# A change to a kernel

A Trainium2 kernel in raw Bass. Each change is traced through the code before it is run; then its result is given, and at the end why.

## The inputs

From the reference program:

~~~python
kernel_name = 'mk_conv_preact_d4_conv_nhwc64_99d737'
~~~

The reference program's inputs, by name, type and shape:

~~~text
x: float32 [4, 128, 64, 64]
L0_conv_W_in: float32 [256, 64]
L0_conv_conv_w: float32 [128, 4]
L0_conv_conv_b: float32 [128]
L0_conv_W_x: float32 [36, 128]
L0_conv_W_dt: float32 [128, 4]
L0_conv_b_dt: float32 [128]
L0_conv_A_log: float32 [128, 16]
L0_conv_Dp: float32 [128]
L0_conv_W_out: float32 [64, 128]
L1_conv_W_in: float32 [256, 64]
L1_conv_conv_w: float32 [128, 4]
L1_conv_conv_b: float32 [128]
L1_conv_W_x: float32 [36, 128]
L1_conv_W_dt: float32 [128, 4]
L1_conv_b_dt: float32 [128]
L1_conv_A_log: float32 [128, 16]
L1_conv_Dp: float32 [128]
L1_conv_W_out: float32 [64, 128]
L2_conv_conv_w: float32 [16, 128]
L2_conv_W1: float32 [3456, 3456]
L2_conv_b1: float32 [3456]
L2_conv_W2: float32 [3456, 3328]
L2_conv_b2: float32 [3328]
L2_conv_out_w: float32 [128, 13]
~~~

## The kernel

This version passes the check below. Parts that the changes do not touch are left out, as marked.

~~~python
import concourse.bass as bass
from concourse import mybir
from contextlib import ExitStack
fp32 = mybir.dt.float32
fp32r = mybir.dt.float32r
fp16 = mybir.dt.float16
bf16 = mybir.dt.bfloat16
ALU = mybir.AluOpType
ACT = mybir.ActivationFunctionType
AX = mybir.AxisListType
EXP_LN_TABLES = "natural_log_exp_and_others"
P = 128
B, T, N, F = 4, 128, 64, 64
PIX = N * F
G = F // 2
# ... lines 16 to 18 left out
TAPS = 4
BANK = 512
def wait(eng, sem, value):
    if isinstance(value, int) and value <= 0:
        return
    eng.wait_ge(sem, value)
class Memory:
    def __init__(self, nc, tag):
        self.nc, self.tag, self.stack = nc, tag, ExitStack()
    def __enter__(self):
        self.stack.__enter__()
        return self
    def __exit__(self, *e):
        return self.stack.__exit__(*e)
    def sb(self, name, shape, dt=fp32):
        return self.stack.enter_context(self.nc.sbuf_tensor(f"{self.tag}_{name}", shape, dt))
    def ps(self, name, shape, dt=fp32):
        return self.stack.enter_context(self.nc.psum_tensor(f"{self.tag}_{name}", shape, dt))
class Semaphores:
    def __init__(self, nc):
        self.nc, self.stack, self.taken = nc, ExitStack(), []
    def __call__(self, name):
        self.taken.append(self.stack.enter_context(self.nc.semaphore(name)))
# ... lines 42 to 48 left out
            def _(sp):
                for s in self.taken:
                    sp.sem_clear(s)
# ... lines 52 to 108 left out
            def _(pe):
                pe.wait_ge(s_chain, 1)
                nc.tensor.matmul(mean_ps[:, 0:B * G], C["mean_of_pairs"][:, :], pair_sum[:, :],
                                 start=True, stop=True).then_inc(s_mean, 1)
                pe.wait_ge(s_chain, 6)
                nc.tensor.matmul(var_ps[:, 0:B * G], C["mean_of_sums"][:, :], spread[:, :],
                                 start=True, stop=True).then_inc(s_var, 1)
            @block.scalar
            def _(act):
                act.wait_ge(s_chain, 7)
                nc.scalar.activation(root[:, :], var[:, :], ACT.Sqrt).then_inc(s_root, 1)
def mamba_weights(nc, sem, tag, W, C, M):
    with Memory(nc, tag + "w") as m:
# ... lines 122 to 142 left out
        with nc.Block() as block:
            @block.sync
            def _(sp):
                col = lambda a: a.rearrange("(p o) -> p o", o=1)
                sp.dma_start(w_in[:, :, :], W["W_in"].rearrange("(h p) f -> p h f", p=P)).then_inc(s_load, 16)
                sp.dma_start(cw[:, :], W["conv_w"]).then_inc(s_load, 16)
                sp.dma_start(wx[:, :], W["W_x"]).then_inc(s_load, 16)
                sp.dma_start(wdt[:, :], W["W_dt"]).then_inc(s_load, 16)
                sp.dma_start(wout[:, :], W["W_out"]).then_inc(s_load, 16)
                sp.dma_start(dp[:, :], col(W["Dp"])).then_inc(s_load, 16)
                sp.dma_start(M["conv_b"][:, :], col(W["conv_b"])).then_inc(s_load, 16)
                sp.dma_start(M["b_dt"][:, :], col(W["b_dt"])).then_inc(s_load, 16)
                sp.dma_start(M["A"][:, :], W["A_log"]).then_inc(s_load, 16)
            @block.scalar
            def _(act):
                act.wait_ge(s_load, 9 * 16)
                nc.scalar.activation(M["A"][:, :], M["A"][:, :], ACT.Exp).then_inc(s_exp, 1)
            @block.vector
            def _(dve):
                dve.wait_ge(s_load, 9 * 16)
                for k in range(TAPS):
                    back = TAPS - 1 - k
# ... lines 165 to 198 left out
def mamba_norm(nc, sem, tag, scale_g, bias_g, C, scale_c, bias_c):
    with Memory(nc, tag + "n") as m:
        rows = m.sb("rows", [1, 2, B, 2, F])
# ... lines 202 to 206 left out
            def _(dve):
                for k, src in enumerate((scale_g, bias_g)):
                    for copy in range(2):
                        for e in range(2):
                            nc.vector.tensor_copy(
                                rows[0:1, k, :, copy, :].rearrange("p b (g e) -> p b g e", e=2)[:, :, :, e],
                                src[0:1, :].rearrange("p (b g) -> p b g", b=B)).then_inc(s_rows, 1)
                dve.wait_ge(s_cols, 2 * B)
                for k, dst in enumerate((scale_c, bias_c)):
                    nc.vector.tensor_copy(dst[:, :].rearrange("p (b c) -> p b c", b=B),
                                          cols[:, k * B:(k + 1) * B].unsqueeze(2).to_broadcast([P, B, CHUNKS // B]))
            @block.tensor
            def _(pe):
                pe.wait_ge(s_rows, 8)
                for k in range(2):
                    for b in range(B):
                        nc.tensor.matmul(cols[:, k * B + b:k * B + b + 1],
                                         rows[0:1, k, b, :, :].rearrange("p c f -> p (c f)"),
                                         C["one"][0:1, 0:1], start=True, stop=True).then_inc(s_cols, 1)
CHUNK_N = 8
CHUNKS = B * N // CHUNK_N
COLS = CHUNK_N * F
# ... lines 229 to 236 left out
def mamba_layer(nc, sem, tag, X, C, M, scale_c, bias_c):
    c_dram = nc.dram_tensor(f"{tag}_c_rows", (2, S, TOK), fp32, kind="Internal").ap()
    with Memory(nc, tag) as m:
# ... lines 240 to 261 left out
        s_edge = sem(f"{tag}_edges_cleared")
# ... lines 263 to 294 left out
        s_x = sem(f"{tag}_x_updated")
        def half(h):
            return slice(h * HALF, (h + 1) * HALF)
        def load_xs(sp, n):
            wait(sp, s_turn, n)
            src = X[:, bass.ds(n * COLS, COLS)].rearrange("p (n f) -> p n f", f=F)
# ... lines 301 to 311 left out
        def pe_prep(pe, n, par, k):
# ... lines 313 to 320 left out
            if k in (1, 2):
# ... lines 322 to 324 left out
                src = xt[:, half(h)].rearrange("p (j t) -> p j t", t=T)
                dst = prep_ps[:, half(h)].rearrange("p (j t) -> p j t", t=T)
                for pair in range(2):
                    back = 2 * pair
# ... lines 329 to 426 left out
        def act_unit(act, c, par, s):
# ... lines 428 to 434 left out
            nc.scalar.activation(seq(decay[:, s % DECAYS, :]), seq(dt[:, par, :]), ACT.Exp,
                                 scale=M["A"][:, s:s + 1]).then_inc(s_decay, 1)
# ... lines 437 to 480 left out
        def pool_prep(pool, n, par, k):
# ... lines 482 to 490 left out
            if k == 13:
# ... lines 492 to 494 left out
                nc.gpsimd.tensor_tensor(dtu[:, par, :], dt[:, par, :], u[:, :], ALU.mult).then_inc(s_dtu, 1)
        def pool_product(pool, c, par, s):
# ... lines 497 to 499 left out
            nc.gpsimd.tensor_tensor(state[:, s % STATES, :], state[:, s % STATES, :], c_row[:, s % C_ROWS, :],
                                    ALU.mult).then_inc(s_hc, 1)
# ... lines 502 to 552 left out
        with nc.Block() as block:
            @block.sync
            def _(sp):
                sp.wait_ge(s_edge, 1)
                load_xs(sp, 0)
                load_xs(sp, 1)
                write_c(sp, 0, 0)
                for c in range(CHUNKS):
                    for k in range(S):
                        sp_unit(sp, c, c % 2, k, c < LAST)
                sp.wait_ge(s_xs, 32 * CHUNKS)
                sp.wait_ge(s_cw, 16 * CHUNKS)
                for i in range(C_ROWS):
                    sp.wait_ge(s_crow[i], 16 * CHUNKS * S // C_ROWS)
            @block.tensor
            def _(pe):
                for k in range(S):
                    pe_prep(pe, 0, 0, k)
                run(pe, pe_unit)
                for s in range(S - LAG, S):
                    pe_sum(pe, LAST, LAST % 2, s)
                pe_out(pe, LAST, False)
            @block.scalar
            def _(act):
                act.preload_act_table_set(EXP_LN_TABLES)
                for k in range(S):
                    act_prep(act, 0, 0, k)
                run(act, act_both)
            @block.vector
            def _(dve):
                for k in range(S):
                    dve_prep(dve, 0, 0, k)
                run(dve, dve_unit)
                dve_gate(dve, LAST, LAST % 2)
                dve_add(dve, LAST)
            @block.gpsimd
            def _(pool):
                nc.gpsimd.memset(xs[0:1, :, 1, :], 0.0).then_inc(s_edge, 1)
                nc.gpsimd.memset(zero[:, :], 0.0).then_inc(s_edge, 1)
                for slot in range(DECAYS):
                    nc.gpsimd.memset(decay[:, slot, :].rearrange("p (q t) -> p q t", t=T)[:, :, 0:1],
                                     0.0).then_inc(s_zero, 1)
                for k in range(S):
                    pool_prep(pool, 0, 0, k)
                run(pool, pool_unit)
                pool_product(pool, LAST, LAST % 2, S - 1)
GRID = 4
SIDE = N // GRID
L = SIDE * SIDE
ROWS = GRID * GRID * B
TOP = L // 10
OC = P // 10 + 1
HID = TOP * P + L
KT = HID // P
# ... lines 607 to 609 left out
ROWS_PER_BANK = 16
PAIRS_OF_PARTS = ((0, 0), (0, 1), (0, 2), (1, 0), (1, 1), (2, 0))
TERMS = len(PAIRS_OF_PARTS)
def top_blocks(nc, sem, tag, X, C, W, scale_g, bias_g):
    rec_dram = nc.dram_tensor(f"{tag}_rec", (3, 2, ROWS, WCOLS), bf16, kind="Internal").ap()
    with Memory(nc, tag) as m:
# ... lines 616 to 632 left out
        with Memory(nc, tag + "a") as a:
            xn = a.sb("xn", [P, B * PIX])
            shared = a.sb("shared", [P, HID])
            small = a.sb("small", [P, 3 * P])
# ... lines 637 to 641 left out
            keep = a.sb("keep", [ROWS, L])
# ... lines 643 to 659 left out
            s_load = sem(f"{tag}_small_loaded")
# ... lines 661 to 668 left out
            s_step = sem(f"{tag}_choice_step")
# ... lines 670 to 674 left out
            with nc.Block() as block:
                @block.sync
                def _(sp):
                    sp.dma_start(conv_w, W["conv_w"]).then_inc(s_load, 16)
                    sp.dma_start(out_w, W["out_w"]).then_inc(s_load, 16)
                    for i in range(WSLOTS):
                        load_tile(sp, i)
                @block.gpsimd
                def _(pool):
                    nc.gpsimd.memset(shift, 0.0).then_inc(s_clear, 1)
                @block.scalar
                def _(act):
                    act.preload_act_table_set(EXP_LN_TABLES)
                    act.wait_ge(s_score, 1)
                    nc.scalar.activation(ex[:, :], score_ps[0:ROWS, 0:L], ACT.Exp,
                                         accum_out=total[:, 0:1]).then_inc(s_exp, 1)
                    for i in range(0, ROWS // 2, 2):
                        act.wait_ge(s_xt, i + 1)
                        wait(act, s_feat, i - 1)
                        nc.scalar.activation(xt[:, i % 2 * 2:i % 2 * 2 + 2, :, :].rearrange("p a b c -> p (a b c)"),
                                             xt_ps[i % 2][:, :], ACT.Copy).then_inc(s_xtc[0], 1)
                @block.vector
                def _(dve):
                    n_step = [0]
                    def step(ins):
                        n_step[0] += 1
                        ins.then_inc(s_step, 1)
                        dve.wait_ge(s_step, n_step[0])
# ... lines 703 to 705 left out
                    nc.vector.tensor_tensor(out_left[:, :], out_w, out_bf[:, 0, :], ALU.subtract).then_inc(s_parts, 1)
# ... lines 707 to 709 left out
                    nc.vector.tensor_tensor(out_bf[:, 2, :], out_left[:, :], out_bf[:, 1, :], ALU.subtract).then_inc(s_parts, 1)
# ... lines 711 to 713 left out
                    for e in range(2):
                        for k, src in enumerate((scale_g, bias_g)):
                            nc.vector.tensor_copy(per_col[:, k, :].rearrange("p (g e) -> p g e", e=2)[:, :, e],
                                                  src[:, :]).then_inc(s_mul, 1)
# ... lines 718 to 726 left out
                    for n in range(B):
                        for i in range(GRID):
                            nc.vector.tensor_tensor(xn_v[:, i, n], x_v[:, i, n], col(0, n), ALU.mult).then_inc(s_mul, 1)
                    for n in range(B):
                        for i in range(GRID):
                            dve.wait_ge(s_mul, 4 + n * GRID + i + 1)
                            nc.vector.tensor_tensor(xn_v[:, i, n], xn_v[:, i, n], col(1, n), ALU.add).then_inc(s_xn, 1)
# ... lines 734 to 736 left out
                    src = prob[:, :]
                    for k in range(4):
                        step(nc.vector.max(best[:, k, :], src))
                        if k < 3:
                            step(nc.vector.match_replace(out=left[:, k % 2, :], in_to_replace=best[:, k, :],
                                                         in_values=src, imm_value=-1.0))
                            src = left[:, k % 2, :]
                    edge = best[:, (TOP - 1) // 8, (TOP - 1) % 8:(TOP - 1) % 8 + 1]
# ... lines 745 to 758 left out
                    nc.vector.tensor_tensor(keep[:, :], keep[:, :], prob[:, :], ALU.add).then_inc(s_pick, 1)
# ... lines 760 to 767 left out
                    for h in range(2):
# ... lines 769 to 771 left out
                        nc.vector.tensor_tensor(
                            picker[:, h, :, :], picker[:, h, :, :],
                            feat[:, KT - 2 + h, :].unsqueeze(2).to_broadcast([P, ROWS, TOP]), ALU.mult).then_inc(s_pick, 1)
# ... lines 775 to 780 left out
                    for q in range(4):
                        rows = slice(q * ROWS_PER_BANK, (q + 1) * ROWS_PER_BANK)
# ... lines 783 to 785 left out
                def _(pe):
# ... lines 787 to 817 left out
                    for i in range(ROWS // 2):
# ... lines 819 to 821 left out
                        for rr in range(2):
                            r = 2 * i + rr
                            q, at = divmod(r, ROWS_PER_BANK)
# ... lines 825 to 829 left out
        with Memory(nc, tag + "b") as b_:
# ... lines 831 to 847 left out
            s_kept = sem(f"{tag}_rec_written")
# ... lines 849 to 858 left out
            with nc.Block() as block:
                @block.sync
                def _(sp):
                    sp.dma_start(b1[:, :], W["b1"].rearrange("(o n) -> o n", o=1)).then_inc(s_bias, 16)
                    sp.dma_start(b2[:, :], W["b2"].rearrange("(o n) -> o n", o=1)).then_inc(s_bias, 16)
                    for i in range(WSLOTS, len(tiles)):
                        load_tile(sp, i)
                    for part, ready in ((0, s_high), (1, s_mid), (2, s_low)):
                        sp.wait_ge(ready, len(pieces(OUT)))
                        for c, width in ((0, WCOLS), (1, OUT - WCOLS)):
                            sp.dma_start(rec_dram[part, c, :, 0:width],
                                         rec[part][c * ROWS:(c + 1) * ROWS, 0:width]).then_inc(s_kept, 16)
                    sp.wait_ge(s_kept, 6 * 16)
                @block.tensor
                def _(pe):
# ... lines 874 to 894 left out
                    for j in range(16):
                        pe.wait_ge(s_relu, ready[j])
                        rows = P if 16 + j < KT else ROWS
# ... lines 898 to 905 left out
                def _(act):
                    act.wait_ge(s_used, 2 * KT)
                    for i, lo, hi, n in pieces(HID):
                        nc.scalar.activation(hidden[0:n, i * BANK + lo:i * BANK + hi], acc[i][0:n, lo:hi],
                                             ACT.Relu).then_inc(s_relu, 1)
                    act.wait_ge(s_used, 4 * KT)
                    for i, lo, hi, n in pieces(OUT):
                        nc.scalar.activation(rec[0][0:n, i * BANK + lo:i * BANK + hi], acc[i][0:n, lo:hi],
                                             ACT.Copy).then_inc(s_high, 1)
                    for x, (i, lo, hi, n) in enumerate(pieces(OUT)):
                        act.wait_ge(s_left, x + 1)
                        at = slice(i * BANK + lo, i * BANK + hi)
                        nc.scalar.activation(rec[1][0:n, at], rec_left[0:n, at], ACT.Copy).then_inc(s_mid, 1)
                @block.vector
                def _(dve):
# ... lines 921 to 928 left out
                    for x, (i, lo, hi, n) in enumerate(pieces(OUT)):
                        dve.wait_ge(s_high, max(y for y, piece in enumerate(pieces(OUT)) if piece[0] == i) + 1)
                        at = slice(i * BANK + lo, i * BANK + hi)
                        nc.vector.tensor_tensor(rec_left[0:n, at], acc[i][0:n, lo:hi], rec[0][0:n, at],
                                                ALU.subtract).then_inc(s_left, 1)
                    for x, (i, lo, hi, n) in enumerate(pieces(OUT)):
                        dve.wait_ge(s_left, x + 1)
                        dve.wait_ge(s_mid, x + 1)
                        at = slice(i * BANK + lo, i * BANK + hi)
                        nc.vector.tensor_tensor(rec[2][0:n, at], rec_left[0:n, at], rec[1][0:n, at],
                                                ALU.subtract).then_inc(s_low, 1)
        with Memory(nc, tag + "c") as c_:
# ... lines 941 to 945 left out
            with nc.Block() as block:
                @block.sync
                def _(sp):
                    for term, (copy, _) in enumerate(PAIRS_OF_PARTS):
                        for c, n in ((0, WCOLS // L), (1, OC - WCOLS // L)):
                            first = term * OC + c * (WCOLS // L)
                            sp.dma_start(grid[first:first + n, :].rearrange("o (r l) -> o r l", l=L),
                                         rec_dram[copy, c, :, 0:n * L].rearrange("r (o l) -> o r l", l=L)).then_inc(s_grid, 16)
                @block.tensor
                def _(pe):
                    pe.wait_ge(s_grid, 2 * TERMS * 16)
                    for i in range(ROWS // 2):
                        wait(pe, s_add, i - 7)
                        nc.tensor.matmul(acc[i % 8][:, :], out_wt[:, :], grid[:, i * BANK:(i + 1) * BANK],
                                         start=True, stop=True).then_inc(s_o, 1)
                @block.vector
                def _(dve):
                    Xv = X[:, :].rearrange("p (n h w) -> p n h w", n=B, h=N)
                    for i in range(ROWS // 2):
                        g, n = divmod(2 * i, B)
                        gi, gj = divmod(g, GRID)
                        dve.wait_ge(s_o, i + 1)
                        at = Xv[:, n:n + 2, gi * SIDE:(gi + 1) * SIDE, gj * SIDE:(gj + 1) * SIDE]
                        nc.vector.tensor_tensor(
                            at, at, acc[i % 8][:, :].rearrange("p (n h w) -> p n h w", n=2, h=SIDE), ALU.add).then_inc(s_add, 1)
# ... lines 971 to 999 stand in the diff
        quad = m.sb("quad", [P, N // 2 * G])
        four = m.sb("four", [P, N // 2 * G // 2])
        s_step = sem(f"{tag}_average_step")
        with nc.Block() as block:
            @block.vector
            def _(dve):
                n_step = [0]
                def step(ins):
                    n_step[0] += 1
                    ins.then_inc(s_step, 1)
                    dve.wait_ge(s_step, n_step[0])
                for b in range(B):
                    xv = X[:, b * PIX:(b + 1) * PIX].rearrange("p (q e) -> p q e", e=2)
                    rows = pair[:, :].rearrange("p (y e g) -> p y e g", e=2, g=G)
# ... lines 1014 to 1016 left out
                    per = lambda t: t[:, b * G:(b + 1) * G].unsqueeze(1).to_broadcast([P, N // 2, G])
                    step(nc.vector.tensor_tensor(pair[:, :], xv[:, :, 0], xv[:, :, 1], ALU.add))
                    step(nc.vector.tensor_tensor(qv, rows[:, :, 0, :], rows[:, :, 1, :], ALU.add))
                    step(nc.vector.scalar_tensor_tensor(qv, qv, 0.25, per(scale_g), ALU.mult, ALU.mult))
                    step(nc.vector.tensor_tensor(ov, qv, per(bias_g), ALU.add))
# ... lines 1022 to 1024 left out
                    step(nc.vector.tensor_tensor(four[:, :], o2[:, :, 0], o2[:, :, 1], ALU.add))
                    step(nc.vector.tensor_tensor(o4, f[:, :, 0, :], f[:, :, 1, :], ALU.add))
                    step(nc.vector.tensor_scalar(o4, o4, 0.25, None, ALU.mult))
def attention(nc, sem, tag, C, n, small, full, small_out):
    W = min(BANK, n)
    NB = n // W
    MT = n // P
    QT = n // P
    PARTS = min(2, NB)
    KEYS = n // PARTS
    PMT = KEYS // P
    EXPW = min(2 * BANK, KEYS)
    EXN = n // EXPW
    SLOTS = min(4, 2 * NB)
    G4 = MT // NB
    V = 2 * P + 16
# ... lines 1041 to 1048 stand in the diff
        s_sb = m.sb("s_sb", [P, 2, n])
        eh = m.sb("eh", [P, PARTS, KEYS], fp16)
        el = m.sb("el", [P, PARTS, KEYS], fp16)
        et = m.sb("et", [P, 2, 2 * PARTS, PMT, P], fp16)
        tile_max = m.sb("tile_max", [P, 2, NB])
        row_max = m.sb("row_max", [P, 1])
        shift = m.sb("shift", [P, 2])
        inv = m.sb("inv", [P, 2])
        low = m.sb("low", [P, 2, P])
        out = m.sb("out", [P, 2, P])
        s_ps = [m.ps(f"s_ps{i}", [P, BANK]) for i in range(SLOTS)]
        o_ps = [m.ps(f"o_ps{i}", [P, BANK]) for i in range(2)]
        t_ps = m.ps("t_ps", [P, BANK])
# ... lines 1062 to 1067 left out
        s_s = sem(f"{tag}_scores")
        s_copy = sem(f"{tag}_scores_copied")
        s_rmax = sem(f"{tag}_row_max")
        s_neg = sem(f"{tag}_shift_ready")
        s_eh = sem(f"{tag}_exp_high")
        s_e = sem(f"{tag}_exp_ready")
        s_el = sem(f"{tag}_exp_low")
        s_et = [sem(f"{tag}_exp_turned{i}") for i in range(2 * PARTS)]
        s_pv = sem(f"{tag}_values_added")
        s_inv = sem(f"{tag}_denominator_inverse")
        s_low = sem(f"{tag}_low_values_scaled")
# ... lines 1079 to 1084 stand in the diff
            count = b * BLOCKS + blk
            if b >= 2:
                wait(dve, s_s, (b - 1) * QT * NB)
                for part in range(PARTS):
                    wait(dve, s_vt[part], 32 * (b - 1))
            if full:
                rows = W // F
                src = X[:, b * PIX + blk * W:b * PIX + (blk + 1) * W].rearrange("p (h g e) -> p h g e", h=rows, e=2)
                x = xn[:, :]
                dst = x.rearrange("p (h g e) -> p h g e", h=rows, e=2)
                per = lambda t: t[:, b * G:(b + 1) * G].unsqueeze(1).unsqueeze(3).to_broadcast([P, rows, G, 2])
                wait(dve, s_xl, count)
                nc.vector.tensor_tensor(dst, src, per(scale_g), ALU.mult).then_inc(s_mul, 1)
                dve.wait_ge(s_mul, count + 1)
                nc.vector.tensor_tensor(dst, dst, per(bias_g), ALU.add).then_inc(s_xn, 1)
                dve.wait_ge(s_xn, count + 1)
            else:
                x = small[:, b, cols]
            nc.vector.tensor_copy(xh[:, b % 2, cols], x).then_inc(s_xh, 1)
            dve.wait_ge(s_xh, count + 1)
            nc.vector.tensor_tensor(xl[:, b % 2, cols], x, xh[:, b % 2, cols], ALU.subtract).then_inc(s_xl, 1)
# ... lines 1106 to 1109 left out
        def pe_scores(pe, b, i, par, kb):
            r = b * QT + i
            step = r * NB + kb
            if kb == 0:
                wait(pe, s_xl, (b + 1) * BLOCKS)
            wait(pe, s_copy, step + 1 - SLOTS)
            mine = bass.ds(i * P, P)
            keys = slice(kb * W, (kb + 1) * W)
# ... lines 1118 to 1121 left out
        def pe_values(pe, b, i, par, kb):
            r = b * QT + i
            for mt in range(kb * G4, (kb + 1) * G4):
                part, j = mt // PMT, mt % PMT
# ... lines 1126 to 1129 left out
                if j == 0:
                    wait(pe, s_vt[part], 32 * (b + 1))
# ... lines 1132 to 1144 left out
        def pe_turn(pe, b, i, par):
            r = b * QT + i
            wait(pe, s_out, r + 1)
            wait(pe, s_x, r)
            nc.tensor.transpose(t_ps[:, 0:P], out[:, par, :], C["ident"][:, :]).then_inc(s_ot, 1)
        def act_exp(act, b, i, par, j):
            r = b * QT + i
            part, off = j * EXPW // KEYS, j * EXPW % KEYS
            if j == 0:
                wait(act, s_neg, r + 1)
            if off == 0 and not is_first(b, i, 0):
                wait(act, s_et[(1 - par) * PARTS + part], turned_before(r, par))
            src = s_sb[:, par, j * EXPW:(j + 1) * EXPW]
            nc.scalar.activation(eh[:, part, off:off + EXPW], src, ACT.Exp, bias=shift[:, par:par + 1]).then_inc(s_eh, 1)
            nc.scalar.activation(src, src, ACT.Exp, bias=shift[:, par:par + 1]).then_inc(s_e, 1)
        def act_low(act, b, i, par):
# ... lines 1161 to 1163 left out
            nc.scalar.activation(low[:, par, :], o_ps[par][:, 0:P], ACT.Copy, scale=inv[:, par:par + 1]).then_inc(s_low, 1)
        def pool_low(pool, b, i, par, j):
            r = b * QT + i
            part, off = j * EXPW // KEYS, j * EXPW % KEYS
            wait(pool, s_eh, r * EXN + j + 1)
            wait(pool, s_e, r * EXN + j + 1)
            if off == 0 and not is_first(b, i, 0):
                wait(pool, s_et[(1 - par) * PARTS + part], turned_before(r, par))
            nc.gpsimd.tensor_tensor(el[:, part, off:off + EXPW], s_sb[:, par, j * EXPW:(j + 1) * EXPW],
                                    eh[:, part, off:off + EXPW], ALU.subtract).then_inc(s_el, 1)
        def dve_scores(dve, b, i, par, kb):
            r = b * QT + i
            wait(dve, s_s, r * NB + kb + 1)
            if not is_first(b, i, 1):
                wait(dve, s_el, (r - 2) * EXN + kb * W // EXPW + 1)
            nc.vector.tensor_scalar(s_sb[:, par, kb * W:(kb + 1) * W], s_ps[(par * NB + kb) % SLOTS][:, 0:W], 0.0, None,
                                    ALU.add, ALU.max, accum_out=tile_max[:, par, kb:kb + 1]).then_inc(s_copy, 1)
        def dve_shift(dve, b, i, par):
            r = b * QT + i
            wait(dve, s_copy, (r + 1) * NB)
            wait(dve, s_neg, r)
            nc.vector.tensor_reduce(row_max[:, :], tile_max[:, par, :], axis=AX.X, op=ALU.max).then_inc(s_rmax, 1)
# ... lines 1186 to 1188 left out
            nc.vector.tensor_scalar(shift[:, par:par + 1], row_max[:, :], -1.0, SHIFT_UP, ALU.mult,
                                    ALU.add).then_inc(s_neg, 1)
        def dve_inverse(dve, b, i, par):
            r = b * QT + i
            wait(dve, s_pv, (r + 1) * PARTS)
            nc.vector.reciprocal(inv[:, par:par + 1], o_ps[par][:, 2 * P:2 * P + 1]).then_inc(s_inv, 1)
        def dve_out(dve, b, i, par):
            r = b * QT + i
            wait(dve, s_low, r + 1)
            wait(dve, s_ot, r - 1)
            nc.vector.scalar_tensor_tensor(out[:, par, :], o_ps[par][:, P:2 * P], inv[:, par:par + 1], low[:, par, :],
                                           ALU.mult, ALU.add).then_inc(s_out, 1)
        def dve_update(dve, b, i, par):
            r = b * QT + i
            wait(dve, s_ot, r + 1)
            if full:
# ... lines 1205 to 1211 stand in the diff
            if not isinstance(i, int):
                return b, i - lag, (par + lag) % 2
            r = b * QT + i - lag
            return (r // QT, r % QT, r % 2) if 0 <= r < B * QT else None
        INVERSE_AT, OUT_AT, TURN_AT, UPDATE_AT = 0, min(1, NB - 1), min(2, NB - 1), min(4, NB - 1)
        def pe_slot(pe, b, i, par):
            now, values, done = (behind(b, i, par, k) for k in (0, 2, 3))
            for kb in range(NB):
                if now:
                    pe_scores(pe, *now, kb)
                if values:
                    pe_values(pe, *values, kb)
                if done and kb == TURN_AT:
                    pe_turn(pe, *done)
        def act_slot(act, b, i, par):
            exps, done = (behind(b, i, par, k) for k in (1, 3))
            for j in range(EXN):
                if exps:
                    act_exp(act, *exps, j)
                if done and j == 0:
                    act_low(act, *done)
# ... lines 1233 to 1237 left out
        def dve_slot(dve, b, i, par):
            now, done = (behind(b, i, par, k) for k in (0, 3))
            for kb in range(NB):
                if done and kb == INVERSE_AT:
                    dve_inverse(dve, *done)
                if now:
                    dve_scores(dve, *now, kb)
                if now and kb == NB - 1:
                    dve_shift(dve, *now)
                if done and kb == OUT_AT:
# ... lines 1248 to 1253 stand in the diff
                        stage(dve, b + 1, blk)
        def slots(eng, slot):
            for b in range(B):
                for i in range(LEAD):
                    slot(eng, b, i, i % 2)
                if QT > LEAD:
                    with eng.Fori(LEAD // 2, QT // 2) as k:
                        slot(eng, b, 2 * k, 0)
                        slot(eng, b, 2 * k + 1, 1)
            for i in range(3):
                slot(eng, B, i, i % 2)
# ... lines 1265 to 1272 stand in the diff
                            ready = r * EXN + (part + 1) * EXN // PARTS
                            wait(sp, s_pv, (r - 2) * PARTS + part + 1)
                            wait(sp, s_eh, ready)
                            sp.dma_start_transpose(et[:, 0, slot, :, :], eh[:, part, :]).then_inc(s_et[slot], 16)
                            wait(sp, s_el, ready)
                            sp.dma_start_transpose(et[:, 1, slot, :, :], el[:, part, :]).then_inc(s_et[slot], 16)
                            if i == 0:
                                wait(sp, s_xl, (b + 1) * BLOCKS)
                                wait(sp, s_pv, (r - 1) * PARTS + part + 1)
                                tiles = slice(part * PMT, (part + 1) * PMT)
                                keys = slice(part * KEYS, (part + 1) * KEYS)
                                sp.dma_start_transpose(vt[:, tiles, 0:P], xl[:, b % 2, keys]).then_inc(s_vt[part], 16)
                                sp.dma_start_transpose(vt[:, tiles, P:2 * P], xh[:, b % 2, keys]).then_inc(s_vt[part], 16)
            @block_.tensor
            def _(pe):
                slots(pe, pe_slot)
            @block_.scalar
            def _(act):
                act.preload_act_table_set(EXP_LN_TABLES)
                slots(act, act_slot)
            @block_.vector
            def _(dve):
                nc.vector.memset(vt[:, :, 2 * P:2 * P + 1], 1.0).then_inc(s_one, 1)
                for blk in range(BLOCKS):
                    stage(dve, 0, blk)
                slots(dve, dve_slot)
# ... lines 1299 to 1340 stand in the diff
    s_x = sem("x_loaded")
    with Memory(nc, "constants") as m:
        pick = m.sb("pick", [P, S * P])
        with nc.Block() as block:
            @block.sync
            def _(sp):
                for b in range(B):
                    sp.dma_start(X[:, b * PIX:(b + 1) * PIX], x[b].rearrange("t n f -> t (n f)")).then_inc(s_x, 16)
                sp.wait_ge(s_x, B * 16)
            @block.vector
            def _(dve):
                nc.vector.memset(C["mean_of_pairs"][:, :], 1.0 / (2 * P))
                nc.vector.memset(C["mean_of_sums"][:, :], 1.0 / (P * 2 * N))
                nc.vector.memset(C["one"][:, :], 1.0)
                dve.wait_ge(s_done, 3)
                nc.vector.tensor_copy(C["pick"][:, :], pick[:, :])
            @block.gpsimd
            def _(pool):
                nc.gpsimd.memset(C["ident"][:, :], 0.0).then_inc(s_set, 1)
                nc.gpsimd.memset(pick[:, :], 0.0).then_inc(s_set, 1)
                pool.wait_ge(s_set, 2)
                nc.gpsimd.affine_select(out=C["ident"][:, :], in_=C["ident"][:, :], compare_op=ALU.not_equal, fill=1.0,
                                        base=0, pattern=[[-1, P]], channel_multiplier=1).then_inc(s_done, 1)
                rows = pick[:, :].rearrange("k (s m) -> k s m", m=P)
                for part in range(2):
                    if part:
                        pool.wait_ge(s_done, part + 1)
                    nc.gpsimd.affine_select(out=rows, in_=rows, compare_op=ALU.not_equal, fill=1.0,
                                            base=-BLOCK * part, pattern=[[-1, S], [0, P]],
                                            channel_multiplier=1).then_inc(s_done, 1)
def store_x(nc, sem, X, out):
    s = sem("x_stored")
    with nc.Block() as block:
        @block.sync
        def _(sp):
            for b in range(B):
                sp.dma_start(out[b].rearrange("t n f -> t (n f)"), X[:, b * PIX:(b + 1) * PIX]).then_inc(s, 16)
            sp.wait_ge(s, B * 16)
def program(nc, ins, out):
    stack = ExitStack()
    with stack:
        def sem(name):
            return stack.enter_context(nc.semaphore(name))
        def sb(name, shape, dt=fp32):
            return stack.enter_context(nc.sbuf_tensor(name, shape, dt))
        X = sb("X", [P, B * PIX])
        C = {"ident": sb("ident", [P, P]), "mean_of_pairs": sb("mean_of_pairs", [P, P]),
             "mean_of_sums": sb("mean_of_sums", [P, P]), "one": sb("one", [P, P])}
        scale_g = sb("scale_g", [P, B * G])
        bias_g = sb("bias_g", [P, B * G])
        with Memory(nc, "mamba") as m:
            C["pick"] = m.sb("pick", [P, S * P], fp32r)
            constants(nc, sem, C, ins["x"], X)
            for layer in range(2):
                tag = f"l{layer}"
                with Memory(nc, tag + "m") as lm, Semaphores(nc) as sem_l:
                    M = {"w_u": lm.sb("w_u", [P, 2 * D]), "w_z": lm.sb("w_z", [P, D]), "w_dt": lm.sb("w_dt", [P, D]),
# ... lines 1398 to 1403 left out
                    W = {k: ins[f"L{layer}_conv_{k}"] for k in
                         ("W_in", "conv_w", "conv_b", "W_x", "W_dt", "b_dt", "A_log", "Dp", "W_out")}
                    mamba_weights(nc, sem_l, tag, W, C, M)
                    group_norm_stats(nc, sem_l, tag + "g", X, C, scale_g, bias_g)
                    mamba_norm(nc, sem_l, tag, scale_g, bias_g, C, scale_c, bias_c)
                    mamba_layer(nc, sem_l, tag, X, C, M, scale_c, bias_c)
        group_norm_stats(nc, sem, "l2g", X, C, scale_g, bias_g)
        top_blocks(nc, sem, "l2", X, C, {k: ins[f"L2_conv_{k}"] for k in
                   ("conv_w", "W1", "b1", "W2", "b2", "out_w")}, scale_g, bias_g)
        group_norm_stats(nc, sem, "l3g", X, C, scale_g, bias_g)
        attend(nc, sem, "l3", X, C, scale_g, bias_g)
        store_x(nc, sem, X, out)
def kernel(**inputs):
# ... lines 1417 to 1420 left out
    arrays, ins = {}, {}
    for name, a in inputs.items():
        a = np.ascontiguousarray(a)
        arrays[f"in_{name}"] = a
        ins[name] = nc.dram_tensor(f"in_{name}", a.shape, mybir.dt.from_np(a.dtype), kind="ExternalInput").ap()
# ... lines 1426 to 1428 left out
~~~

## The check

Each version is built for the chip and then run in the instruction-level simulator with its race detector on. The run must end, and the outputs must be finite and agree with the reference within bounds. A version can fail by a data race, a semaphore race, a deadlock, NaN or inf, wrong values, a read of memory that it has not written, or a refusal by the build. The simulator fills memory that was never written with NaN and refuses most reads of bytes that still belong to an earlier tile. The race detector takes semaphore waits and drains, with what follows from them, as order. Queue order serves between TensorE's matmuls and transposes, except in the row-tile case below; on another engine it does not order a compute instruction's write after an earlier compute instruction's read, whatever the distance. It also counts as data races, when nothing orders them, two engines on one PSUM bank and 32-partition quadrant, reads included; two matmuls from different row tiles of one tiling mode into one bank and quadrant; and two Pool instructions in which different Q7 cores both read or both write the same 16 partitions, the cores being counted from each operand's start partition. A wait on an engine's compute instruction covers its earlier compute instructions. Most reads of SBUF or PSUM bytes last written under another tensor's name are refused, padding included.

## Change 1, to the kernel above

~~~diff
--- before.py
+++ after.py
@@ -971,29 +971,40 @@
 SHIFT_UP = 10.0
 def attend(nc, sem, tag, X, C, scale_g, bias_g):
     n2, n4 = PIX // 4, PIX // 16
-    kept = {2: nc.dram_tensor(f"{tag}_kept2", (P, B * n2), fp32, kind="Internal").ap(),
-            4: nc.dram_tensor(f"{tag}_kept4", (P, B * n4), fp32, kind="Internal").ap()}
+    size = {k: (N // k + 2) ** 2 for k in (2, 4)}
+    kept = {k: nc.dram_tensor(f"{tag}_kept{k}", (P, B, size[k]), fp32, kind="Internal").ap() for k in (2, 4)}
     with Memory(nc, tag + "p") as pm:
         pooled = {2: pm.sb("pool2", [P, B, n2]), 4: pm.sb("pool4", [P, B, n4])}
-        result = {2: pm.sb("out2", [P, B, n2]), 4: pm.sb("out4", [P, B, n4])}
+        result = {k: pm.sb(f"out{k}", [P, B, size[k]]) for k in (2, 4)}
         average(nc, sem, tag, X, pooled, scale_g, bias_g)
         for scale, n in ((4, n4), (2, n2)):
             attention(nc, sem, f"{tag}s{scale}", C, n, pooled[scale], None, result[scale])
-        move(nc, sem, tag + "keep", [(kept[k], result[k][:, :, :].rearrange("p b n -> p (b n)")) for k in (2, 4)])
-    attention(nc, sem, f"{tag}s1", C, PIX, None, (X, scale_g, bias_g), None)
-    with Memory(nc, tag + "q") as pm:
-        result = {2: pm.sb("out2", [P, B, n2]), 4: pm.sb("out4", [P, B, n4])}
-        move(nc, sem, tag + "back", [(result[k][:, :, :].rearrange("p b n -> p (b n)"), kept[k]) for k in (2, 4)])
-        for scale in (2, 4):
-            enlarge(nc, sem, f"{tag}e{scale}", X, result[scale], scale)
-def move(nc, sem, tag, pairs):
-    s = sem(f"{tag}_moved")
+        keep(nc, sem, tag, kept, result)
+    attention(nc, sem, f"{tag}s1", C, PIX, None, (X, scale_g, bias_g, kept), None)
+def keep(nc, sem, tag, kept, result):
+    s_side = sem(f"{tag}_sides_copied")
+    s_edge = sem(f"{tag}_ends_copied")
+    s_kept = sem(f"{tag}_small_kept")
     with nc.Block() as block:
+        @block.vector
+        def _(dve):
+            views = []
+            for k in (4, 2):
+                w = N // k
+                view = result[k][:, :, :].rearrange("p b (y x) -> p b y x", x=w + 2)
+                views.append((w, view))
+                for to, at in ((0, 1), (w + 1, w)):
+                    nc.vector.tensor_copy(view[:, :, 1:w + 1, to], view[:, :, 1:w + 1, at]).then_inc(s_side, 1)
+            for n, (w, view) in enumerate(views):
+                dve.wait_ge(s_side, 2 * n + 2)
+                for to, at in ((0, 1), (w + 1, w)):
+                    nc.vector.tensor_copy(view[:, :, to, :], view[:, :, at, :]).then_inc(s_edge, 1)
         @block.sync
         def _(sp):
-            for dst, src in pairs:
-                sp.dma_start(dst, src).then_inc(s, 16)
-            sp.wait_ge(s, 16 * len(pairs))
+            for n, k in enumerate((4, 2)):
+                sp.wait_ge(s_edge, 2 * n + 2)
+                sp.dma_start(kept[k], result[k][:, :, :]).then_inc(s_kept, 16)
+            sp.wait_ge(s_kept, 32)
 def average(nc, sem, tag, X, pooled, scale_g, bias_g):
     with Memory(nc, tag + "v") as m:
         pair = m.sb("pair", [P, N * G])
@@ -1041,8 +1052,16 @@
     LEAD = min(4, QT)
     with Memory(nc, tag) as m:
         if full:
-            X, scale_g, bias_g = full
+            X, scale_g, bias_g, kept = full
             xn = m.sb("xn", [P, W])
+            W2, W4 = N // 2 + 2, N // 4 + 2
+            small2 = m.sb("small2", [P, W2 * W2])
+            small4 = m.sb("small4", [P, W4 * W4])
+            part2 = m.sb("part2", [P, 2, W2])
+            tall2 = m.sb("tall2", [P, 2, W2])
+            step4 = m.sb("step4", [P, 1, W4])
+            tall4 = m.sb("tall4", [P, 2, W4])
+            side4 = m.sb("side4", [P, 2, 2, N // 4])
         xh = m.sb("xh", [P, 2, n], fp16)
         xl = m.sb("xl", [P, 2, n], fp16)
         vt = m.sb("vt", [P, MT, V], fp16)
@@ -1079,6 +1098,16 @@
         s_out = sem(f"{tag}_normalised")
         s_ot = sem(f"{tag}_output_turned")
         s_x = sem(f"{tag}_x_updated")
+        s_small = sem(f"{tag}_small_loaded")
+        s_part2 = sem(f"{tag}_half_size_part")
+        s_tall2 = sem(f"{tag}_half_size_rows")
+        s_mid2 = sem(f"{tag}_half_size_middle_added")
+        s_side2 = sem(f"{tag}_half_size_sides_added")
+        s_step4 = sem(f"{tag}_quarter_size_step")
+        s_tall4 = sem(f"{tag}_quarter_size_rows")
+        s_side4 = sem(f"{tag}_quarter_size_sides")
+        s_mid4 = sem(f"{tag}_quarter_size_middle_added")
+        s_band = sem(f"{tag}_band_added")
         BLOCKS = n // W
         def stage(dve, b, blk):
             cols = slice(blk * W, (blk + 1) * W)
@@ -1205,7 +1234,72 @@
                 at = X[:, bass.ds(i * P + b * PIX, P)]
                 nc.vector.tensor_tensor(at, at, t_ps[:, 0:P], ALU.add).then_inc(s_x, 1)
             else:
-                nc.vector.tensor_copy(small_out[:, b, bass.ds(i * P, P)], t_ps[:, 0:P]).then_inc(s_x, 1)
+                w = {PIX // 4: N // 2, PIX // 16: N // 4}[n]
+                rows = P // w
+                to = small_out[:, b, bass.ds((i * rows + 1) * (w + 2) + 1, rows * (w + 2))]
+                nc.vector.tensor_copy(to.rearrange("p (y x) -> p y x", x=w + 2)[:, :, 0:w],
+                                      t_ps[:, 0:P].rearrange("p (y x) -> p y x", x=w)).then_inc(s_x, 1)
+        def dve_band(dve, b, i, e, kb):
+            r = b * QT + i
+            rows = X[:, bass.ds(i * P + b * PIX, P)]
+            x2 = rows.rearrange("p (y x s) -> p y x s", y=2, s=2)
+            x4 = rows.rearrange("p (y x s) -> p y x s", y=2, s=4)
+            w2, w4 = N // 2, N // 4
+            if kb == 1:
+                if isinstance(i, int) and i == 0:
+                    wait(dve, s_small, 32 * (b + 1))
+                wait(dve, s_tall2, r)
+                near = small2[:, bass.ds(i * W2, 3 * W2)].rearrange("p (y x) -> p y x", x=W2)
+                nc.vector.tensor_scalar(part2[:, :, :], near[:, 0:3:2, :], 0.25, None, ALU.mult).then_inc(s_part2, 1)
+                wait(dve, s_tall4, 2 * r)
+                near = small4[:, bass.ds((i - e) * (W4 // 2), 3 * W4)].rearrange("p (y x) -> p y x", x=W4)
+                nc.vector.tensor_tensor(step4[:, :, :], near[:, 2 * e:2 * e + 1, :], near[:, 1:2, :],
+                                        ALU.subtract).then_inc(s_step4, 1)
+            if kb == 2:
+                wait(dve, s_part2, r + 1)
+                wait(dve, s_side2, 2 * r)
+                mid = small2[:, bass.ds((i + 1) * W2, W2)].unsqueeze(1).to_broadcast([P, 2, W2])
+                nc.vector.scalar_tensor_tensor(tall2[:, :, :], mid, 0.75, part2[:, :, :],
+                                               ALU.mult, ALU.add).then_inc(s_tall2, 1)
+                wait(dve, s_step4, r + 1)
+                wait(dve, s_mid4, r)
+                wait(dve, s_side4, 2 * r)
+                mid = small4[:, bass.ds((i - e) * (W4 // 2) + W4, W4)]
+                for y, share in enumerate((0.125, 0.375) if e else (0.375, 0.125)):
+                    nc.vector.scalar_tensor_tensor(tall4[:, y, :], step4[:, 0, :], share, mid,
+                                                   ALU.mult, ALU.add).then_inc(s_tall4, 1)
+            if kb == 3:
+                wait(dve, s_tall2, r + 1)
+                for to in range(2):
+                    nc.vector.scalar_tensor_tensor(x2[:, :, :, to], tall2[:, :, 1:w2 + 1], 0.75, x2[:, :, :, to],
+                                                   ALU.mult, ALU.add).then_inc(s_mid2, 1)
+                wait(dve, s_tall4, 2 * r + 2)
+                wait(dve, s_band, 2 * r)
+                for to in range(2):
+                    nc.vector.tensor_tensor(side4[:, to, :, :], tall4[:, :, 2 * to:2 * to + w4], tall4[:, :, 1:w4 + 1],
+                                            ALU.subtract).then_inc(s_side4, 1)
+            if kb == 4:
+                wait(dve, s_mid2, 2 * r + 2)
+                for to in range(2):
+                    nc.vector.scalar_tensor_tensor(x2[:, :, :, to], tall2[:, :, 2 * to:2 * to + w2], 0.25, x2[:, :, :, to],
+                                                   ALU.mult, ALU.add).then_inc(s_side2, 1)
+            if kb == 5:
+                wait(dve, s_side2, 2 * r + 2)
+                mid = tall4[:, :, 1:w4 + 1].unsqueeze(3).to_broadcast([P, 2, w4, 4])
+                nc.vector.tensor_tensor(x4, x4, mid, ALU.add).then_inc(s_mid4, 1)
+            if kb == 6:
+                wait(dve, s_mid4, r + 1)
+                wait(dve, s_side4, 2 * r + 2)
+                sides = side4[:, :, :, :].rearrange("p s y x -> p y x s")
+                for at, share in ((slice(0, 4, 3), 0.375), (slice(1, 3), 0.125)):
+                    nc.vector.scalar_tensor_tensor(x4[:, :, :, at], sides, share, x4[:, :, :, at],
+                                                   ALU.mult, ALU.add).then_inc(s_band, 1)
+        def bands(b, i, par):
+            if not full or b == B:
+                return []
+            if not isinstance(i, int):
+                return [(b, i, par)]
+            return {0: [], 1: [(b, 0, 0)], 2: [(b, 1, 1)], 3: [(b, 2, 0), (b, 3, 1)]}[i]
         def is_first(b, i, upto):
             return isinstance(i, int) and b * QT + i <= upto
         def behind(b, i, par, lag):
@@ -1248,6 +1342,8 @@
                     dve_out(dve, *done)
                 if done and kb == UPDATE_AT:
                     dve_update(dve, *done)
+                for band in bands(b, i, par):
+                    dve_band(dve, *band, kb)
             if isinstance(i, int) and b + 1 < B:
                 for blk in range(BLOCKS):
                     if blk * LEAD // BLOCKS == i:
@@ -1265,8 +1361,16 @@
         with nc.Block() as block_:
             @block_.sync
             def _(sp):
+                def load_small(b):
+                    wait(sp, s_band, 2 * b * QT)
+                    for tile, k in ((small2, 2), (small4, 4)):
+                        sp.dma_start(tile[:, :], kept[k][:, b, :]).then_inc(s_small, 16)
+                if full:
+                    load_small(0)
                 for b in range(B):
                     for i in range(QT):
+                        if full and i == QT - 1 and b + 1 < B:
+                            load_small(b + 1)
                         r, par = b * QT + i, i % 2
                         for part in range(PARTS):
                             slot = par * PARTS + part
@@ -1299,42 +1403,6 @@
             @block_.gpsimd
             def _(pool):
                 slots(pool, pool_slot)
-def enlarge(nc, sem, tag, X, small, scale):
-    w = N // scale
-    half = scale // 2
-    far = [(half - k - 0.5) / scale for k in range(half)]
-    with Memory(nc, tag) as m:
-        part = m.sb("part", [P, N * w])
-        tall = m.sb("tall", [P, N * w])
-        wide = m.sb("wide", [P, N * N])
-        s_step = sem(f"{tag}_resize_step")
-        with nc.Block() as block:
-            @block.vector
-            def _(dve):
-                n_step = [0]
-                def done(ins):
-                    n_step[0] += 1
-                    ins.then_inc(s_step, 1)
-                def stretch(src, dst, tmp):
-                    for k, weight in enumerate(far):
-                        done(nc.vector.tensor_scalar(tmp, src, weight, None, ALU.mult))
-                        dve.wait_ge(s_step, n_step[0])
-                        for phase, at, by, edge in ((k, slice(1, w), slice(0, w - 1), 0),
-                                                    (scale - 1 - k, slice(0, w - 1), slice(1, w), w - 1)):
-                            done(nc.vector.scalar_tensor_tensor(dst[:, at, phase, :], src[:, at, :], 1.0 - weight,
-                                                                tmp[:, by, :], ALU.mult, ALU.add))
-                            done(nc.vector.tensor_copy(dst[:, edge, phase, :], src[:, edge, :]))
-                        dve.wait_ge(s_step, n_step[0])
-                for b in range(B):
-                    src = small[:, b, :].rearrange("p (h w) -> p h w", w=w)
-                    stretch(src, tall[:, :].rearrange("p (h s w) -> p h s w", s=scale, w=w),
-                            part[:, 0:w * w].rearrange("p (h w) -> p h w", w=w))
-                    stretch(tall[:, :].rearrange("p (h w) -> p w h", w=w),
-                            wide[:, :].rearrange("p (h w s) -> p w s h", w=w, s=scale),
-                            part[:, :].rearrange("p (h w) -> p w h", w=w))
-                    xb = X[:, b * PIX:(b + 1) * PIX]
-                    done(nc.vector.tensor_tensor(xb, xb, wide[:, :], ALU.add))
-                    dve.wait_ge(s_step, n_step[0])
 def constants(nc, sem, C, x, X):
     s_set = sem("constants_set")
     s_done = sem("constants_done")
~~~

### Trace

1. The diff, hunk by hunk.
 - `attend`/`keep`: `kept[k]` becomes (P, B, (N/k+2)²) and `result[k]` becomes a bordered grid. `move` and `enlarge` go. `keep` fills the borders on VectorE and stores on SP, with `s_side`, `s_edge` and `s_kept`.
 - `attention` memory: `small2`, `small4`, `part2`, `tall2`, `step4`, `tall4` and `side4`, only when `full`.
 - Ten new semaphores, among them `s_tall2`, `s_tall4` and `s_band`.
 - `dve_update`, small case: writes a bordered view of `small_out`. New functions: `dve_band` and `bands`.
 - `dve_slot`: a `for band in bands(b, i, par)` loop inside the `kb` loop.
 - SP: `load_small(0)` first, and `load_small(b + 1)` at `i == QT - 1`.
 - `enlarge` removed.

2. `keep` and the border. For k=4, w=16 and the row pitch is 18. For i=0, `dve_update` starts at 1·18+1 = 19 with rows = 8. For i=1 it starts at 9·18+1 = 163 and runs 144, ending at 307 of 324. For k=2, i=7 starts at 29·34+1 = 987 and runs 136 to 1123 of 1156. Both are in bounds.
 The side copies fill columns 0 and w+1 of rows 1..w. The row copies wait for `s_side` at 2, then 4, and copy whole rows, so the corners get data. SP waits for `s_edge` at 2, then 4, before each store, and for `s_kept` at 32 at the end. Every byte of `kept` is written before the later load.

3. SBUF in the full attention, in bytes per partition.
 - X 65536; four constants 2048; `scale_g` and `bias_g` 1024: 68608.
 - `xn` 2048: 70656. New tiles 4624+1296+272+272+72+144+256 = 6936: 77592.
 - `xh` and `xl` 32768: 110360. `vt` 32·272·2 = 17408: 127768. `s_sb` 32768: 160536.
 - `eh` and `el` 16384: 176920. `et` 32768: 209688. Small statistics 84; `low` and `out` 2048: 211820.
 The Trainium skill's SBUF page gives 224 − 16 KiB, about 208 KiB. About 1 KiB remains. Rounding each small tile up to 32 bytes costs under 200 bytes, so it fits on the printed lines. Lines 1062 to 1067, standing between the PSUM tiles and the semaphores, are left out.

4. Does a band change X before it has been normalised for the scores? `stage` for batch b runs in the lead slots of batch b−1, or before all slots for b=0, and `dve.wait_ge(s_mul, count + 1)` follows each read of X. The bands of batch b start in slot (b, 1). That closes the write after read.

5. Can SP block at `load_small(b + 1)`? It waits for `s_band` at 2(b+1)·32, that is, all bands of batch b, before issuing the transposes of tile 31. By the schedule, band 31 belongs to slot 31. That slot needs scores of tile 31 and values of tiles up to 29, whose transposes are already issued. Nothing there needs tile 31's own transposes. This wait makes no cycle by itself.

6. First bands, b=0. `bands` gives slot 0 nothing, slot 1 band 0, slot 2 band 1, slot 3 bands 2 and 3. Here QT = 32 and LEAD = 4, so all four slots are unrolled with integer i.
 Slot 1, band 0 (r=0): at kb=1 it waits for `s_small` at 32, and its zero waits return at once. `part2` is written and `s_part2` = 1; `step4` is written and `s_step4` = 1. At kb=2, `wait(dve, s_part2, 1)` passes and `tall2` is written with `s_tall2` = 1; `s_tall4` becomes 2. At kb=3 `s_mid2` = 2 and `s_side4` = 2. At kb=4 `s_side2` = 2; at kb=5 `s_mid4` = 1; at kb=6 `s_band` = 2.
 Reads of X halves follow waits on `s_mid2`, `s_side2` and `s_mid4`, so the read-modify-write chain is ordered.
 Slot 2, band 1 (r=1): kb=1 waits for `s_tall2` ≥ 1 and `s_tall4` ≥ 2, both met. kb=2 waits for `s_side2` ≥ 2, `s_mid4` ≥ 1 and `s_side4` ≥ 2, met. kb=3 waits for `s_band` ≥ 2, met. At the end `s_tall2` = 2, `s_tall4` = 4, `s_band` = 4.

7. Slot 3 holds two bands. Are they run one after the other or interleaved? The loop reads
 `for kb in range(NB):` … `for band in bands(b, i, par):` `dve_band(dve, *band, kb)`,
 with the band loop at the depth of the other `if` lines in the `kb` body. So at each kb, band 2 emits its piece and then band 3 emits its piece.
 kb=1, band 2 (r=2): `wait(dve, s_tall2, r)` asks for 2, met; `wait(dve, s_tall4, 2 * r)` asks for 4, met.
 kb=1, band 3 (r=3): `wait(dve, s_tall2, r)` asks for 3. `s_tall2` is incremented only by the `tall2` instruction under `if kb == 2:`, once per band. Bands 0 and 1 have given 2. The third increment is band 2's, at kb=2 of this same slot, later in the VectorE stream.
 VectorE therefore waits for an instruction that stands behind the wait in its own queue. No other engine increments `s_tall2`, and the ScalarE/VectorE queues are strict FIFO in the Trainium skill's PSUM page, so nothing passes the wait.

8. Does something make that wait vanish? `wait` returns early only for an integer value ≤ 0; here r is the integer 3, so `eng.wait_ge(sem, 3)` is emitted. Does `not full` empty the list? For `l3s1`, `full` is the tuple, so the bands run. Could `s_tall2` start above 0? It is a fresh semaphore named for this attention.
 The same shape recurs: at kb=2 band 3 would want `s_side2` ≥ 6, and at kb=3 `s_band` ≥ 6, both of which band 2 supplies only at kb=4 and kb=6. With one band per slot, as in slots 1 and 2 and the dynamic loop, all these are met.

9. Anything earlier that stops the run? Operands: `x4[:, :, :, at]` has three free dims (2, 16, 2) and the permuted `sides` matches it. `small4` at i=31, e=1 covers 30·9 to 30·9+54 = 324, the end. `near[:, 0:3:2, :]` is a stepped slice of two rows. VectorE takes at most one PSUM input, and bands use none.
 Semaphores: ten more names in each of three attentions, including two that never use them. The total cannot be formed, since many `sem(...)` lines are left out.
 Races in slots 1 and 2: each overwrite of `part2`, `step4`, `tall2`, `tall4` and `side4` follows a wait for its last reader, as in step 6. No earlier fault is found.

10. Weighing. The self-wait of step 7 is met in slot 3 of batch 0 on every schedule. VectorE stops at `wait(dve, s_tall2, 3)`; PE, ScalarE and SP then starve in turn. Less certain dangers are the semaphore total and the roughly 1 KiB of SBUF left, neither shown to fail. The forecast is a deadlock.

Verdict before the run: it deadlocks (chance of passing: 3 in 100).

### Result

The version deadlocked.

~~~text
DeadlockException: Deadlock detected!
simulate(): machine quiescent with 42 timeline(s) still parked — deadlock:
  core 0 I-13842: parked on SemWait { wait: SyncWait { sync_type: semaphore, id: 180, ant_name: Some("l3s1_exp_high"), wait_mode: sem_ge_imm, wait_value: Some(14), wait_reg: None }, receive_overhead_ns: 0 }
  core 0 I-15370: parked on SemWait { wait: SyncWait { sync_type: semaphore, id: 183, ant_name: Some("l3s1_scores_copied"), wait_mode: sem_ge_imm, wait_value: Some(27), wait_reg: None }, receive_overhead_ns: 29 }
~~~

## Trying a fix

Step 7 found it. `l3s1_scores_copied` at 27 is PE's wait for score step 30 (tile 3, kb 6); VectorE's 26 copies end at tile 3, kb 1. `l3s1_exp_high` at 14 is SP's tile 3. Band 3 must start after band 2 ends.

~~~diff
--- before.py
+++ after.py
@@ -1343,5 +1343,8 @@
                 if done and kb == UPDATE_AT:
                     dve_update(dve, *done)
-                for band in bands(b, i, par):
+                for band in bands(b, i, par)[:1]:
+                    dve_band(dve, *band, kb)
+            for band in bands(b, i, par)[1:]:
+                for kb in range(NB):
                     dve_band(dve, *band, kb)
             if isinstance(i, int) and b + 1 < B:
~~~

In slot 3 of each batch, band 2 now ends at kb 6 before band 3 begins, so `s_tall2`, `s_side2` and `s_band` reach the counts that band 3 awaits. Its update comes three slots later, in slot 6, behind `s_ot`, which follows a later `dve_out`. No tile or semaphore is added. The remaining risk is a fault past the old stop: a race in the dynamic loop, the reload of `small2` and `small4`, or values out of bounds; none is seen. Chance of passing: 88 in 100.

The patched version passed the check.

The run confirms the cause: with band 3 emitted after band 2, VectorE passes slot 3 and the rest, the later bands and reloads included, passes the check; the patched version was not run on a chip. The patch cures the fault. Band 3 need not start only after all of band 2, as the try has it: its `kb == 1` piece has only to stand behind band 2's `kb == 2` piece, its `kb == 2` piece behind band 2's `kb == 5` piece, and its `kb == 3` piece behind band 2's `kb == 6` piece. The patch gives up the spreading of band 3 over slot 3's `kb` steps: its pieces now stand together behind them. Slot 3 alone holds two bands, so no other place needs mending.

## Why change 1 failed

The rule is that VectorE runs its stream in order, so it cannot pass a wait whose count needs an increment that stands later in that stream. It comes from the engine's queue: a chip would hang too, since the Trainium skill's PSUM page calls the VectorE queue strict FIFO.

Before the change, `enlarge` did the same work as one sequence: `done` counted each instruction as it was emitted, and each wait asked for `n_step[0]`, a count already standing in front of it.

The trace in hindsight. The forecast was right. Step 7 decided it, and step 8 closed the ways that the wait could vanish.

The failing run settles the two open doubts of steps 3 and 9, both resting partly on left-out lines: the version built and ran in the simulator up to slot 3, so the roughly 1 KiB of remaining SBUF and the ten extra semaphores per attention did not stop it. The trace named no second fault, and the patched version, which changes only where band 3 is emitted, shows none. Its pass also bears out the ordering traced in steps 4 to 6.

To carry over. When a staged body is issued for two items in the same step loop of one engine, follow the second item's reuse waits and check that the first item's increments stand earlier in that engine's stream, above all in the irregular slots that catch up a lag.
